# A change to a kernel

A Trainium2 kernel in raw Bass. Each change is traced through the code before it is run; then its result is given, and at the end why.

## The inputs

From the reference program:

~~~python
kernel_name = 'mk_conv_seq_d4_conv_nchw128_73e15d'
~~~

The reference program's inputs, by name, type and shape:

~~~text
x: float32 [4, 128, 64, 64]
L0_conv_gn_w: float32 [128]
L0_conv_gn_b: float32 [128]
L0_conv_qkv_w: float32 [384, 128]
L0_conv_qkv_b: float32 [384]
L0_conv_proj_w: float32 [128, 128]
L0_conv_proj_b: float32 [128]
L1_conv_bias0: float32 [128]
L1_conv_w: float32 [128, 128, 3, 3]
L1_conv_gamma: float32 [128]
L1_conv_beta: float32 [128]
L1_conv_bias1: float32 [128]
L1_conv_alpha: float32 [128]
L1_conv_bias2: float32 [128]
L2_conv_ln_g: float32 [128]
L2_conv_ln_b: float32 [128]
L2_conv_W_in: float32 [128, 512]
L2_conv_b_in: float32 [512]
L2_conv_conv_w: float32 [256, 4]
L2_conv_conv_b: float32 [256]
L2_conv_W_x: float32 [256, 40]
L2_conv_dt_w: float32 [8, 256]
L2_conv_dt_b: float32 [256]
L2_conv_A_log: float32 [256, 16]
L2_conv_D: float32 [256]
L2_conv_W_out: float32 [256, 128]
L2_conv_b_out: float32 [128]
L3_conv_qkv_w: float32 [384, 128]
L3_conv_o1_w: float32 [128, 128]
L3_conv_o2_w: float32 [128, 128]
L3_conv_kln_w: float32 [8, 1, 16]
L3_conv_kln_b: float32 [8, 1, 16]
L3_conv_vln_w: float32 [8, 1, 16]
L3_conv_vln_b: float32 [8, 1, 16]
~~~

## The kernel

This version passes the check below. Parts that the changes do not touch are left out, as marked.

~~~python
from contextlib import ExitStack, contextmanager
import concourse.bass as bass
from concourse import mybir
F32 = mybir.dt.float32
F16 = mybir.dt.float16
BF16 = mybir.dt.bfloat16
ALU = mybir.AluOpType
ACT = mybir.ActivationFunctionType
AX = mybir.AxisListType
B, C, H, W = 4, 128, 64, 64
HW = H * W
N = B * HW
CH = 512
CPB = HW // CH
class Tally:
    def __init__(self, primed=0):
        self.n = primed
        self.loops = []
    def value(self, ahead=0):
        v = self.n + ahead
        for term in self.loops:
            v = term + v
        return v
    def next(self, ahead=0):
        self.n += 1
        return self.value(ahead)
@contextmanager
def counted_loop(eng, count, *tallies):
    before = [t.n for t, _ in tallies]
    with eng.Fori(0, count) as i:
        for t, k in tallies:
            t.loops.append(i * k)
        yield i
        for (t, k), n in zip(tallies, before):
            assert t.n - n == k, (t.n - n, k)
    for (t, k), n in zip(tallies, before):
        t.loops.pop()
        t.n = n + count * k
class Chain:
    def __init__(self, eng, sem):
        self.eng, self.sem, self.done = eng, sem, Tally()
    def step(self, ins):
        ins.then_inc(self.sem, 1)
        self.eng.wait_ge(self.sem, self.done.next())
GROUPS = 8
HEADS = 4
HD = C // HEADS
ET = HW // 128
PAIRS = ET // 2
DT = CH // 128
ABLK = DT * CPB
QBOUND = 4096.0
MROW = 32768.0
def setup_attention(nc, d, X, t):
    with ExitStack() as ctx:
        sem = lambda n: ctx.enter_context(nc.semaphore(n))
        sb = lambda n, s, dt=F32: ctx.enter_context(nc.sbuf_tensor(n, s, dt))
# ... lines 58 to 85 left out
        def _(dve):
            ch = Chain(dve, dve_step)
            for b in range(B):
                dve.wait_ge(x_in[b], 16)
                for k in range(CPB):
                    nc.vector.bn_stats(stats[:, b, k, :], X[:, b * HW + k * CH: b * HW + (k + 1) * CH]).then_inc(dve_step, 1)
                    ch.done.n += 1
                dve.wait_ge(dve_step, ch.done.value())
# ... lines 94 to 110 left out
            for b in range(B):
                xb = X[:, b * HW:(b + 1) * HW]
                nc.vector.tensor_scalar(xb, xb, grp[:, 6, b:b + 1], grp[:, 7, b:b + 1], ALU.mult, ALU.add).then_inc(dve_step, 1)
# ... lines 114 to 126 left out
            ch.step(nc.vector.tensor_copy(row[:], ps[0:1, 16:272]))
            ch.step(nc.vector.tensor_reduce(top[:, 0:1], row[:], AX.X, ALU.max))
            ch.step(nc.vector.tensor_scalar(top[:, 1:2], top[:, 0:1], 1e-3, 1.0 / QBOUND, ALU.max, ALU.mult))
            assert ch.done.n == V_TOP, ch.done.n
            dve.wait_ge(pe_step, 5)
# ... lines 132 to 138 stand in the diff
        @block.tensor
        def _(pe):
            pe.wait_ge(const_in, 16 * len(loads))
            pe.wait_ge(dve_step, V_STAT)
            nc.tensor.matmul(ps[:, 0:B], group_avg[:], cst[:, :, 0], start=True, stop=True).then_inc(pe_step, 1)
# ... lines 144 to 150 left out
            nc.tensor.matmul(ps[0:1, 144:272], bnd[:, 3:4], t.ident[:], start=True, stop=True).then_inc(pe_step, 1)
            pe.wait_ge(dve_step, V_TOP)
            nc.tensor.matmul(ps[:, 300:301], ones_row[:], top[:, 1:2], start=True, stop=True).then_inc(pe_step, 1)
            pe.wait_ge(dve_step, V_TOP + 1)
            nc.tensor.matmul(ps[:, 304:305], t.proj_w[:], vec[:, 2:3], start=True, stop=True).then_inc(pe_step, 1)
V_STAT = B * (CPB + 1)
V_DEV = V_STAT + 4
V_VAR = V_DEV + 1
# ... lines 159 to 164 stand in the diff
        sb = lambda n, s, dt=F32: ctx.enter_context(nc.sbuf_tensor(n, s, dt))
        pst = lambda n, s: ctx.enter_context(nc.psum_tensor(n, s, F32))
# ... lines 167 to 257 stand in the diff
                dve.wait_ge(m_step, ms.next())
                nc.vector.tensor_scalar(MC[:, :, 0], M4[:], -1.0 / MROW, None, ALU.mult).then_inc(m_step, 1)
                dve.wait_ge(m_step, ms.next())
                nc.vector.scalar_tensor_tensor(MC[:, :, 1], M4[:], -1.0 / MROW, MC[:, :, 0], ALU.mult, ALU.subtract).then_inc(m_cols, 1)
# ... lines 262 to 365 stand in the diff
                    m = nc.tensor.matmul(M[96:98, k * 128:(k + 1) * 128], MC[:, k, :], t.ident16[:], start=True, stop=True)
                m.then_inc(m_rows, 1)
            def pair_scores(h, c, j, i):
                if i == 0:
                    pe.wait_ge(exp_done, exf.next())
                e = 2 * j + i
# ... lines 372 to 408 stand in the diff
                        pe.wait_ge(xb_ready, xb.next())
                    for j in range(PAIRS):
                        share = [at[j][k * len(at[j]) // 3:(k + 1) * len(at[j]) // 3] for k in range(3)]
                        if len(at[j]) == 2:
# ... lines 413 to 461 stand in the diff
def binary_conv(nc, d, X):
    with ExitStack() as ctx:
        sem = lambda n: ctx.enter_context(nc.semaphore(n))
        sb = lambda n, s, dt=F32: ctx.enter_context(nc.sbuf_tensor(n, s, dt))
# ... lines 466 to 473 left out
        S = ctx.enter_context(nc.psum_tensor("conv_ps", [128, CPB, CH], F32))
        l1_in, edges, signed, wsigned = sem("l1_in"), sem("edges"), sem("signed"), sem("wsigned")
        cv_mm, cv_out, cv_stat, dve_step, act_step, relu_done, l1_done = (sem(n) for n in
# ... lines 477 to 489 left out
        def _(pe):
            pe.wait_ge(edges, 4)
            pe.wait_ge(wsigned, 1)
            for b in range(B):
                pe.wait_ge(signed, b + 1)
                for k in range(CPB):
                    if b > 0:
                        pe.wait_ge(cv_out, (b - 1) * CPB + k + 1)
# ... lines 498 to 503 left out
        def _(act):
            act.wait_ge(l1_in, 48)
            nc.scalar.activation(ws[:].rearrange("p a b -> p (a b)"), wt[:], ACT.Sign).then_inc(wsigned, 1)
            for b in range(B):
                nc.scalar.activation(XS[:, b, 1:H + 1, 1:W + 1], X[:, b * HW:(b + 1) * HW].rearrange("p (h w) -> p h w", h=H),
                                     ACT.Sign, bias=vec[:, 0:1]).then_inc(signed, 1)
# ... lines 510 to 514 left out
            for b in range(B):
                act.wait_ge(relu_done, 2 * b + 2)
                xb = X[:, b * HW:(b + 1) * HW]
                nc.scalar.activation(xb, xb, ACT.Identity, bias=v[:, 9:10]).then_inc(act_step, 1)
        @block.vector
        def _(dve):
# ... lines 521 to 539 left out
            for b in range(B + 1):
                if b < B:
                    xb = X[:, b * HW:(b + 1) * HW]
# ... lines 543 to 547 left out
                if b >= 1:
                    xb = X[:, (b - 1) * HW:b * HW]
# ... lines 550 to 554 left out
NW = W // WS
# ... lines 556 to 558 left out
NS = 16
SG = 2
GR = NS // SG
DTR = 8
# ... lines 563 to 566 left out
def mamba(nc, d, X):
    with ExitStack() as ctx:
        sem = lambda n: ctx.enter_context(nc.semaphore("l2_" + n))
        sb = lambda n, s, dt=F32: ctx.enter_context(nc.sbuf_tensor("l2_" + n, s, dt))
# ... lines 571 to 574 left out
        ident, avg, ones = sb("ident", [128, 128]), sb("avg", [128, 128]), sb("ones", [128, 128])
        Am = sb("A", [128, DH * NS])
        vec = sb("vec", [128, 22])
        with ExitStack() as c1:
            sb1 = lambda n, s, dt=F32: c1.enter_context(nc.sbuf_tensor("l2_" + n, s, dt))
# ... lines 580 to 603 left out
            def _(dve):
# ... lines 605 to 615 left out
                for h in range(DH):
                    ch.step(nc.vector.tensor_tensor(taps[:, h], w_in[:, h * 128:(h + 1) * 128].unsqueeze(1).to_broadcast([128, KC, 128]),
                                                    ps[:, h, :].rearrange("p (k c) -> p k c", k=KC), ALU.mult))
                    for t in range(KC):
                        before = vec[:, 2 + h:3 + h] if t == 0 else conv_bias[:, h, t - 1:t]
# ... lines 621 to 627 left out
        XC, ZS = sb("xc", [128, 2, DH, CH]), sb("z_silu", [128, 2, DH, CH])
# ... lines 629 to 636 left out
        PB, PC, PY, PF = pst("b_rows", [128, SG, CH]), pst("c_rows_ps", [128, SG, CH]), pst("y_acc", [128, DH, CH]), pst("front", [128, 2, CH])
# ... lines 638 to 640 left out
        var_ln, cv_mm, xc_done, z_mm, zs_done, bc_mm, bc_copied, split, dp_mm = (sem(n) for n in
            ("var_ln", "cv_mm", "xc_done", "z_mm", "zs_done", "bc_mm", "bc_copied", "split", "dp_mm"))
        abs_done, relu_done, exp_done, plus_done, ln_done, delta, dtx_done = (sem(n) for n in
            ("abs_done", "relu_done", "exp_done", "plus_done", "ln_done", "delta", "dtx_done"))
# ... lines 645 to 654 left out
        cols = lambda n: bass.ds(n * CH, CH)
# ... lines 656 to 730 left out
            def chunk(i, q, back, more):
                for g in range(GR):
                    if g == 2 and back:
                        project_out()
                    if g >= 2:
                        accumulate(g - 2)
                    elif back:
                        accumulate(GR - 2 + g)
                    if g < GR - 1:
                        if g != 5 or not more:
                            b_rows(g + 1, q)
                        c_rows(g + 1, q)
                    elif more:
                        spl.n += 5
                        pe.wait_ge(split, spl.value())
                        b_rows(0, 1 - q)
                        c_rows(0, 1 - q)
                    if more:
                        if g == 3 and back:
                            pe.wait_ge(ot_done, ad.next())
                        front(i + 1, 1 - q, g, q)
                state["first"] = False
                if not more:
                    ad.n += 1
# ... lines 755 to 815 left out
            def chunk(i, q, back, more):
                dlt.n += 3
                act.wait_ge(delta, dlt.value())
                decays(q, 0)
                for g in range(GR):
                    act.wait_ge(cb_mm, cbm.next())
                    act.wait_ge(hc_done, hcf.next())
                    nc.scalar.copy(CB[:, g % 2], PC[:]).then_inc(cb_done, 1)
                    if more and g == 5:
                        front(i + 1, 1 - q, 4)
                    if g < GR - 1:
                        decays(q, g + 1)
                    if g == 2 and back:
                        act.wait_ge(op_mm, opm.next())
                        nc.scalar.activation(windows(OT[:]), by_window(PF[:, 0, :]), ACT.Identity, bias=vec[:, 1:2]).then_inc(ot_done, 1)
                    if more and g < GR - 1 and g != 4:
                        front(i + 1, 1 - q, g)
                    if more and g == GR - 2:
                        front(i + 1, 1 - q, g + 1)
# ... lines 835 to 906 left out
            def chunk(i, q, back, more):
                dtxd.n += 1
                dve.wait_ge(dtx_done, dtxd.value())
                for g in range(GR):
                    dve.wait_ge(bb_mm, bbm.next())
                    dve.wait_ge(hc_done, hcf.next())
                    nc.vector.tensor_tensor(HB[:, g % 2], PB[:].unsqueeze(1).to_broadcast([128, DH, SG, CH]),
                                            DTX[:, q].unsqueeze(2).to_broadcast([128, DH, SG, CH]), ALU.mult).then_inc(b_done, 1)
                    if g == 3 and back:
                        residual(i - 1)
                    if more and 1 <= g < GR - 1:
                        front(i + 1, 1 - q, g - 1)
                    if g == GR - 1 and more:
                        front(i + 1, 1 - q, g)
                    dve.wait_ge(b_done, bd.next())
                    dve.wait_ge(da_done, da.next())
                    flat = lambda ap: ap.rearrange("p h k t -> p (h k t)")
                    nc.vector.tensor_tensor_scan(flat(HB[:, g % 2]), flat(DA[:, g % 2]), flat(HB[:, g % 2]), 0.0, ALU.mult, ALU.add).then_inc(scanned, 1)
                    if g == 1 and back:
                        gate(1 - q)
                    if more and g == GR - 2:
                        front(i + 1, 1 - q, g)
# ... lines 929 to 939 left out
            def chunk(i, q, back, more):
                for g in range(GR):
                    pool.wait_ge(scanned, scn.next())
                    pool.wait_ge(cb_done, cbd.next())
                    pool.wait_ge(acc_mm, accf.next())
                    nc.gpsimd.tensor_tensor(HC[:, g % 2], HB[:, g % 2], CB[:, g % 2].unsqueeze(1).to_broadcast([128, DH, SG, CH]), ALU.mult).then_inc(hc_done, 1)
                    hcd.n += 1
                    if g in PAIRED:
                        pool.wait_ge(hc_done, hcd.value())
                        nc.gpsimd.tensor_tensor(HC[:, g % 2, :, 0, :], HC[:, g % 2, :, 0, :], HC[:, g % 2, :, 1, :], ALU.add).then_inc(paired, 1)
# ... lines 950 to 952 left out
TILES = CH // 128
def linear_attention(nc, d, X, out):
    with ExitStack() as ctx:
        sem = lambda n: ctx.enter_context(nc.semaphore(n))
        sb = lambda n, s, dt=F32: ctx.enter_context(nc.sbuf_tensor(n, s, dt))
        kvw, qw, o1, o2, mask, ident = sb("kv_w", [128, 256]), sb("q_w3", [128, 128]), sb("o1_w", [128, 128]), sb("o2_w", [128, 128]), sb("kv_mask", [128, 128]), sb("ident3", [128, 128])
# ... lines 959 to 961 left out
        with ExitStack() as c1:
            sb1 = lambda n, s, dt=F32: c1.enter_context(nc.sbuf_tensor(n, s, dt))
            XB = sb1("x_batch3", [128, HW])
            SQ, KV = sb1("kv_sq", [128, 2, TILES * 256]), sb1("kv_norm", [128, 3, TILES * 256])
            st = sb1("kv_std", [128, 2, TILES * 16])
# ... lines 967 to 971 left out
            xb_ready, kv_mm, sq_done, ss_done, std_done, std_step, scaled, shifted, acc_mm, kvm_done, ai_mm, ai_done, g_mm, g_done, w_step = (
# ... lines 973 to 982 left out
            def _(pe):
                xb, sc, sh, gd, kd, ad = Tally(), Tally(), Tally(), Tally(), Tally(), Tally()
# ... lines 985 to 1068 left out
        U, R, O = sb("gelu_in", [128, 2, CH]), sb("mlp_sum", [128, 2, CH]), sb("out_tile", [128, 4, CH])
        PU, PO = ctx.enter_context(nc.psum_tensor("u_ps", [128, 2, CH], F32)), ctx.enter_context(nc.psum_tensor("o_ps", [128, 2, CH], F32))
        u_mm, u_done, o_mm, r_done, out_done = (sem("mlp_" + n) for n in ("u_mm", "u_done", "o_mm", "r_done", "out_done"))
        stored = [sem(f"mlp_stored{i}") for i in range(4)]
# ... lines 1073 to 1075 left out
        def _(pe):
            for n in range(NC + 1):
                if n < NC:
                    if n >= 2:
                        pe.wait_ge(u_done, n - 1)
                    nc.tensor.matmul(PU[:, n % 2, :], G[:, n // CPB, :], X[:, n * CH:(n + 1) * CH], start=True, stop=True).then_inc(u_mm, 1)
# ... lines 1082 to 1087 left out
        def _(act):
            for n in range(NC + 2):
# ... lines 1090 to 1094 left out
                if n >= 2:
# ... lines 1096 to 1099 left out
                    nc.scalar.activation(O[:, k % 4, :], R[:, k % 2, :], ACT.Gelu).then_inc(out_done, 1)
        @block.vector
        def _(dve):
            for n in range(NC):
# ... lines 1104 to 1106 left out
                nc.vector.tensor_tensor(R[:, n % 2, :], PO[:, n % 2, :], X[:, n * CH:(n + 1) * CH], ALU.add).then_inc(r_done, 1)
        @block.sync
        def _(sp):
            for n in range(NC):
                sp.wait_ge(out_done, n + 1)
                sp.dma_start(out[:, n // CPB, (n % CPB) * CH:(n % CPB + 1) * CH], O[:, n % 4, :]).then_inc(stored[n % 4], 16)
            for i in range(4):
                sp.wait_ge(stored[i], 16 * (NC // 4))
class Kept:
    pass
def program(nc, d, out):
    with ExitStack() as ctx:
        X = ctx.enter_context(nc.sbuf_tensor("x_all", [128, N], F32))
# ... lines 1120 to 1133 stand in the diff
            setup_attention(nc, d, X, t)
            attention(nc, X, t)
        binary_conv(nc, d, X)
        mamba(nc, d, X)
        linear_attention(nc, d, X, out)
def more_arrays(arrays, g, col, np):
# ... lines 1140 to 1147 left out
    arrays["l2_w_bcr"] = np.concatenate([np.tile(two(wx[:, DTR:]), (1, 1, 3)), two(wx[:, :DTR])], axis=2)
# ... lines 1149 to 1154 left out
    arrays["l2_onehot"] = np.tile(np.eye(2 * NS, dtype=np.float32), (3, 1))
# ... lines 1156 to 1160 left out
    for n in "wb":
        kn, vn = g("L3_conv_kln_" + n), g("L3_conv_vln_" + n)
        arrays["l3_ln" + n] = np.tile(np.concatenate([np.reshape(kn, (1, C)), np.reshape(vn, (1, C))], axis=1), (128, 1))
    arrays["l3_mask"] = np.kron(np.eye(H3), np.full((HC3, HC3), 1.0 / HW)).astype(np.float32)
def kernel(**inputs):
    import numpy as np
    import concourse.bacc as bacc
    from concourse.bass_utils import run_bass_kernel_spmd
    g = lambda n: np.asarray(inputs[n])
    col = lambda a: np.reshape(a, (-1, 1))
    arrays = {}
# ... lines 1172 to 1180 stand in the diff
    arrays["l0_vec"] = np.concatenate([col(g("L0_conv_gn_w")), col(g("L0_conv_gn_b")), col(wb[2 * C:]), col(g("L0_conv_proj_b")),
                                       col(wb[:C]), col(wb[C:2 * C]), col(wb[:C]), col(wb[:C])], axis=1)
    cg = C // GROUPS
    arrays["group_avg"] = np.kron(np.eye(GROUPS), np.full((cg, cg), 1.0 / cg)).astype(np.float32)
# ... lines 1185 to 1194 stand in the diff
    d = {}
    for name in arrays:
        arrays[name] = np.ascontiguousarray(arrays[name])
        d[name] = nc.dram_tensor("in_" + name, arrays[name].shape, mybir.dt.from_np(arrays[name].dtype), kind="ExternalInput").ap()
    out = nc.dram_tensor("out", (B, C, HW), F32, kind="ExternalOutput").ap()
    program(nc, d, out.rearrange("b c n -> c b n"))
    r = run_bass_kernel_spmd(nc, [{"in_" + k: v for k, v in arrays.items()}], core_ids=[0])
    return np.reshape(r.results[0]["out"], (B, C, H, W))
~~~

## The check

Each version is built for the chip and then run in the instruction-level simulator with its race detector on. The run must end, and the outputs must be finite and agree with the reference within bounds. A version can fail by a data race, a semaphore race, a deadlock, NaN or inf, wrong values, a read of memory that it has not written, or a refusal by the build. The simulator fills memory that was never written with NaN and refuses most reads of bytes that still belong to an earlier tile.

## Change 1, to the kernel above

~~~diff
--- before.py
+++ after.py
@@ -132,7 +132,9 @@
             ch.step(nc.vector.tensor_copy(t.qk_scale[:, 2:3], ps[:, 300:301]))
             ch.step(nc.vector.reciprocal(t.qk_scale[:, 0:1], t.qk_scale[:, 2:3]))
             ch.step(nc.vector.tensor_scalar(t.qk_scale[:, 1:2], t.qk_scale[:, 2:3], t.qk_scale[:, 2:3], float(C) ** -0.5, ALU.mult, ALU.mult))
-            ch.step(nc.vector.tensor_scalar(t.qk_b[:], t.qk_b[:], t.qk_scale[0:96, 0:1], None, ALU.mult))
+            ch.step(nc.vector.tensor_scalar(t.qk_b[:], t.qk_b[:], t.qk_scale[:, 0:1], None, ALU.mult))
+            qw = t.qk_w[:].rearrange("p h c -> p (h c)")
+            ch.step(nc.vector.tensor_scalar(qw, qw, t.qk_scale[:, 0:1], None, ALU.mult))
             dve.wait_ge(pe_step, 6)
             ch.step(nc.vector.tensor_tensor(t.out_b[:, 0:1], ps[:, 304:305], vec[:, 3:4], ALU.add))
             ch.step(nc.vector.tensor_copy(t.ident16[:], t.ident[:]))
@@ -159,6 +161,10 @@
 V_ABS = V_VAR + 4 + B + 5
 V_BND = V_ABS + 3
 V_TOP = V_BND + 3
+SLOTS = 11
+NP = 8
+SUMMED = [e for e in range(ET) if e % 3 != 2 or e >= 3 * (SLOTS - 1)]
+ADDS = len(SUMMED) - 1
 def attention(nc, X, t):
     with ExitStack() as ctx:
         sem = lambda n: ctx.enter_context(nc.semaphore(n))
@@ -167,91 +173,103 @@
         XB = sb("xn_batch", [128, HW])
         QS = [sb(f"q_stack{i}", [128, HW], F16) for i in range(2)]
         KS = [sb(f"k_stack{i}", [128, HW], F16) for i in range(2)]
-        VS, VN = sb("v_ones", [128, HEADS, ET, HD + 1]), sb("v_next", [128, HEADS, ET, HD + 1])
-        QK32 = sb("qk32", [96, 2, CH])
-        P = sb("probs", [128, 4, 2, CH])
+        VS, VN = sb("v_tiles", [128, HEADS, ET, HD]), sb("v_next", [128, ET, HD])
+        P = sb("probs", [128, NP, 2, CH])
+        PA = sb("prob_sums", [128, 2, CH])
         AO = sb("att_out", [128, HW])
-        OS = sb("out_sums", [128, CH])
-        RS, RD = sb("recip_rows", [128, CH]), sb("recip_diag", [128, DT, 128])
-        R4 = sb("recip", [128, DT])
+        OS, RS = sb("out_sums", [128, CH]), sb("recip_rows", [HD, CH])
         M8 = sb("block_max", [128, DT, CPB])
         M4 = sb("row_max", [128, DT])
         MC = sb("max_cols", [128, DT, 2], F16)
         S, A, O, M = pst("scores", [128, 4, CH]), pst("ring", [128, 2, CH]), pst("out_acc", [128, CH]), pst("misc", [128, CH])
-        xb_ready, ready, v_ready = sem("xb_ready"), sem("l0_ready"), sem("v_ready")
-        ring_mm, ring_free, split_done = sem("ring_mm"), sem("ring_free"), sem("split_done")
+        xb_ready, ready, primed, v_ready = sem("xb_ready"), sem("l0_ready"), sem("l0_primed"), sem("v_ready")
+        ring_mm, ring_free, prep_mm, hi_done, lo_done = sem("ring_mm"), sem("ring_free"), sem("prep_mm"), sem("hi_done"), sem("lo_done")
         m_step, m_cols, m_rows, m_ready = sem("m_step"), sem("m_cols"), sem("m_rows"), sem("m_ready")
-        b_mm, exp_done, pv_done, o_copied = sem("b_mm"), sem("exp_done"), sem("pv_done"), sem("o_copied")
-        den_mm, den_step, rb_mm, rb_copied, num_mm, ao_done = sem("den_mm"), sem("den_step"), sem("rb_mm"), sem("rb_copied"), sem("num_mm"), sem("ao_done")
+        b_mm, exp_done, pv_done, sum_done, o_copied = sem("b_mm"), sem("exp_done"), sem("pv_done"), sem("sum_done"), sem("o_copied")
+        fin_mm, ln_step, rs_done, ao_done = sem("fin_mm"), sem("ln_step"), sem("rs_done"), sem("ao_done")
         pj_mm, pj_done = sem("pj_mm"), sem("pj_done")
         block = ctx.enter_context(nc.Block())
         LAST = CPB - 1
         cols = lambda c: bass.ds(c * CH, CH)
         rows = lambda h: slice(HD * h, HD * h + HD)
+        last_of = lambda p: max(i for i, e in enumerate(SUMMED) if e // 2 <= p)
+        slot_of = lambda p: (2 * p + 1) // 3
+        slot_at = {3: 0, 4: 1, 6: 2, 7: 3, 9: 4, 10: 5, 12: 6, 13: 7, 15: 8}
+        slot_late = {0: 9, 2: 10}
+        COPY, FIN, RECIP, NUM, PROJ, ADD, PREP, HI, LO, ROWS_AT = 2, 4, 5, 6, 7, 8, 9, 10, 11, PAIRS - 1
         def ring(h, c, more):
             at = [[] for _ in range(PAIRS)]
-            follows = h < HEADS - 1 or more
-            prep = [("prep", 0), ("prep", 1)] if follows else []
-            peak = [("max", n) for n in range(ABLK)] if c < LAST or follows else []
-            vals = [("v", g) for g in range(ET // 4)] if (h, c) == (HEADS - 1, 0) and more else []
-            if c < LAST:
-                todo, first = vals + peak, 0
-                for where, p in zip((6, 18), prep):
-                    todo.insert(where, p)
-            else:
-                at[0] += prep
-                todo, first = peak, 2
-            span = PAIRS - 2 - first
-            for i, what in enumerate(todo):
-                at[first + i * span // len(todo)].append(what)
+            if c < LAST or h < HEADS - 1 or more:
+                for n in range(ABLK):
+                    at[n * (PAIRS - 2) // ABLK].append(("max", n))
+            if (h, c) == (HEADS - 1, 0) and more:
+                for g in range(ET // 4):
+                    at[4 + g].append(("v", g))
             return at
         ringed = lambda h, c, more: sum(len(x) for x in ring(h, c, more))
+        prepped = lambda h, more: h < HEADS - 1 or more
         RING = sum(ringed(h, c, True) for h in range(HEADS) for c in range(CPB))
         CHUNKS = HEADS * CPB
-        DEN, RB, NUM, PROJ, ROWS_AT = 2, 4, 6, 8, PAIRS - 1
         def batches(eng, batch, tallies):
             with counted_loop(eng, B - 1, *tallies) as b:
                 batch(b, True)
             batch(B - 1, False)
-        def heads(eng, chunk, more, tallies):
+        def heads(eng, chunk, tallies):
             for h in range(HEADS):
-                chunk(h, 0, (h - 1, LAST) if h > 0 else None)
-                with counted_loop(eng, LAST - 1, *tallies(h)) as turn:
-                    chunk(h, turn + 1, (h, turn))
-                chunk(h, LAST, (h, LAST - 1))
+                chunk(h, 0, 0, (h - 1, LAST) if h > 0 else None)
+                with counted_loop(eng, (LAST - 1) // 2, *[(x, 2 * k) for x, k in tallies(h)]) as turn:
+                    chunk(h, turn * 2 + 1, 1, (h, turn * 2))
+                    chunk(h, turn * 2 + 2, 0, (h, turn * 2 + 1))
+                chunk(h, LAST, 1, (h, LAST - 1))
+        is_last = lambda c: isinstance(c, int) and c == LAST
         @block.gpsimd
         def _(pool):
-            for i, (what, v) in enumerate(((VN[:, :, :, HD:HD + 1], 1.0), (KS[0][96:128, :], MROW), (KS[1][96:128, :], MROW), (OS[:], 1.0))):
+            for i, (what, v) in enumerate(((KS[0][96:128, :], MROW), (KS[1][96:128, :], MROW))):
                 nc.gpsimd.memset(what, v).then_inc(ready, 1)
                 pool.wait_ge(ready, i + 1)
+            pool.wait_ge(primed, 1)
+            ex, pv, sm = Tally(2), Tally(SLOTS), Tally(ADDS)
+            def batch(b, more):
+                def chunk(h, c, q, before):
+                    for i, e in enumerate(SUMMED[1:]):
+                        if i == 0:
+                            pool.wait_ge(pv_done, pv.value())
+                        if i == 0 or e // 2 != SUMMED[i] // 2:
+                            pool.wait_ge(exp_done, ex.value(e // 2 + 1))
+                        if i > 0:
+                            pool.wait_ge(sum_done, sm.value())
+                        src = lambda k: P[:, (k // 2) % NP, k % 2, :]
+                        nc.gpsimd.tensor_tensor(PA[:, q, :], src(0) if i == 0 else PA[:, q, :], src(e), ALU.add).then_inc(sum_done, 1)
+                        sm.n += 1
+                    ex.n += PAIRS
+                    pv.n += SLOTS
+                heads(pool, chunk, lambda h: [(ex, PAIRS), (pv, SLOTS), (sm, ADDS)])
+            batches(pool, batch, [(ex, PAIRS * CHUNKS), (pv, SLOTS * CHUNKS), (sm, ADDS * CHUNKS)])
         @block.vector
         def _(dve):
-            for s, k in ((ring_free, 2), (exp_done, 2), (pv_done, 4), (o_copied, 1), (pj_done, 1)):
-                nc.vector.memset(R4[:, 0:1], 0.0).then_inc(s, k)
+            for s, k in ((ring_free, 2), (exp_done, 2), (pv_done, 2 * SLOTS), (sum_done, ADDS), (o_copied, 1), (pj_done, 1), (primed, 1)):
+                nc.vector.memset(M4[:, 0:1], 0.0).then_inc(s, k)
                 dve.wait_ge(s, k)
-            dve.wait_ge(ready, 4)
-            rmm, rfr, split = Tally(), Tally(2), Tally()
-            ms, mr, dm, ds_, nm, pj, pjd = Tally(), Tally(), Tally(), Tally(), Tally(), Tally(), Tally()
-            def entry(what, nh, nc_, c):
+            dve.wait_ge(ready, 2)
+            rmm, rfr, ppm, hid = Tally(), Tally(2), Tally(), Tally()
+            ms, mr, rsd, pj, pv = Tally(), Tally(), Tally(), Tally(), Tally(2 * SLOTS)
+            def entry(what):
                 kind, n = what
                 bank = A[:, rmm.n % 2, :]
                 dve.wait_ge(ring_mm, rmm.next())
                 if kind == "max":
-                    nc.vector.reduce_max(M8[:, n // CPB, n % CPB:n % CPB + 1], bank, AX.X).then_inc(ring_free, 1)
-                elif kind == "v":
-                    nc.vector.tensor_copy(VN[:, :, 4 * n:4 * n + 4, 0:HD].rearrange("p h t c -> p t h c"),
-                                          bank.rearrange("p (t h c) -> p t h c", t=4, h=HEADS)).then_inc(ring_free, 1)
+                    nc.vector.reduce_max(M8[:, n % DT, n // DT:n // DT + 1], bank, AX.X).then_inc(ring_free, 1)
                 else:
-                    st, lo = ((QS, slice(32, 64)), (KS, slice(64, 96)))[n]
-                    st = st[c[0] % 2]
-                    nc.vector.tensor_scalar(QK32[:, n, :], bank[0:96], t.qk_scale[0:96, 0:1], t.qk_b[:, 2 * c[0] + n:2 * c[0] + n + 1],
-                                            ALU.mult, ALU.add).then_inc(ring_free, 1)
-                    dve.wait_ge(ring_free, rfr.value(1))
-                    nc.vector.tensor_copy(st[0:96, cols(c[1])], QK32[:, n, :]).then_inc(split_done, 1)
-                    dve.wait_ge(split_done, split.next())
-                    nc.vector.tensor_tensor(st[lo, cols(c[1])], QK32[lo, n, :], st[lo, cols(c[1])], ALU.subtract).then_inc(split_done, 1)
-                    dve.wait_ge(split_done, split.next())
+                    quad = bank.rearrange("p (t h c) -> p t h c", t=4, h=HEADS)
+                    nc.vector.tensor_copy(VS[:, 0:HEADS - 1, 4 * n:4 * n + 4, :].rearrange("p h t c -> p t h c"), quad[:, :, 0:HEADS - 1, :])
+                    nc.vector.tensor_copy(VN[:, 4 * n:4 * n + 4, :], quad[:, :, HEADS - 1, :]).then_inc(ring_free, 1)
                 rfr.n += 1
+            def split_low(h, c):
+                dve.wait_ge(prep_mm, ppm.next())
+                dve.wait_ge(hi_done, hid.next())
+                qs, ks = QS[h % 2], KS[h % 2]
+                nc.vector.scalar_tensor_tensor(qs[64:96, cols(c)], M[0:32, :], t.qk_b[0:32, h:h + 1], qs[0:32, cols(c)], ALU.add, ALU.subtract)
+                nc.vector.scalar_tensor_tensor(ks[32:64, cols(c)], M[64:96, :], t.qk_b[64:96, h:h + 1], ks[64:96, cols(c)], ALU.add, ALU.subtract).then_inc(lo_done, 1)
             def row_max(nh, nc_):
                 dve.wait_ge(ring_free, rfr.value())
                 nc.vector.reduce_max(M4[:], M8[:], AX.X).then_inc(m_step, 1)
@@ -262,104 +280,116 @@
                 dve.wait_ge(m_rows, mr.next())
                 nc.vector.tensor_copy(QS[nh % 2][96:98, cols(nc_)], M[96:98, :]).then_inc(m_ready, 1)
             def finish(j, b, h, c):
-                if j == DEN:
-                    dve.wait_ge(den_mm, dm.next())
-                    nc.vector.reciprocal(R4[:], M[:, 0:DT]).then_inc(den_step, 1)
-                    dve.wait_ge(den_step, ds_.next())
-                    nc.vector.tensor_tensor(RD[:], t.ident[:].unsqueeze(1).to_broadcast([128, DT, 128]), R4[:].unsqueeze(2).to_broadcast([128, DT, 128]),
-                                            ALU.mult).then_inc(den_step, 1)
-                    ds_.n += 1
                 if j == NUM:
-                    dve.wait_ge(num_mm, nm.next())
-                    nc.vector.tensor_tensor(AO[rows(h), cols(c)], M[rows(h), :], RS[rows(h), :], ALU.mult).then_inc(ao_done, 1)
-                if j == PROJ and h == HEADS - 1:
+                    dve.wait_ge(rs_done, rsd.next())
+                    nc.vector.tensor_tensor(AO[rows(h), cols(c)], M[0:HD, :], RS[:], ALU.mult).then_inc(ao_done, 1)
+                if j == ADD and h == HEADS - 1:
                     dve.wait_ge(pj_mm, pj.next())
                     xc = X[:, bass.ds(b * HW + c * CH, CH)]
                     nc.vector.scalar_tensor_tensor(xc, M[:], t.out_b[:, 0:1], xc, ALU.add, ALU.add).then_inc(pj_done, 1)
-                    pjd.n += 1
             def batch(b, more):
-                def chunk(h, c, before):
+                def chunk(h, c, q, before):
                     at = ring(h, c if isinstance(c, int) else 1, more)
-                    last = isinstance(c, int) and c == LAST
+                    last = is_last(c)
                     nxt = ((h + 1) % HEADS, 0) if last else (h, c + 1)
                     for j in range(PAIRS):
                         for what in at[j]:
-                            entry(what, *nxt, ((h + 1) % HEADS, c))
+                            if what == ("v", 0):
+                                dve.wait_ge(pv_done, pv.value())
+                            entry(what)
                         if before:
                             finish(j, b, *before)
-                        if j == ROWS_AT and (not last or h < HEADS - 1 or more):
+                        if j == LO and prepped(h, more):
+                            split_low((h + 1) % HEADS, c)
+                        if j == ROWS_AT and (not last or prepped(h, more)):
                             row_max(*nxt)
+                    pv.n += SLOTS
                     if last and h == HEADS - 2 and more:
                         nc.vector.tensor_copy(XB[:], X[:, bass.ds((b + 1) * HW, HW)]).then_inc(xb_ready, 1)
-                heads(dve, chunk, more, lambda h: [(rmm, ringed(h, 1, more)), (rfr, ringed(h, 1, more)), (split, 4 if h < HEADS - 1 or more else 0), (ms, 2), (mr, 1),
-                                                   (dm, 1), (ds_, 2), (nm, 1), (pj, int(h == HEADS - 1)), (pjd, int(h == HEADS - 1))])
-                for j in (DEN, NUM, PROJ):
+                heads(dve, chunk, lambda h: [(rmm, ringed(h, 1, more)), (rfr, ringed(h, 1, more)), (ppm, int(prepped(h, more))), (hid, int(prepped(h, more))),
+                                             (ms, 2), (mr, 1), (rsd, 1), (pj, int(h == HEADS - 1)), (pv, SLOTS)])
+                for j in (NUM, ADD):
                     finish(j, b, HEADS - 1, LAST)
                 if more:
-                    nc.vector.tensor_copy(VS[:], VN[:]).then_inc(v_ready, 1)
+                    nc.vector.tensor_copy(VS[:, HEADS - 1], VN[:]).then_inc(v_ready, 1)
             nc.vector.tensor_copy(XB[:], X[:, 0:HW]).then_inc(xb_ready, 1)
             for g in range(ET // 4):
-                entry(("v", g), 0, 0, None)
+                entry(("v", g))
             for c in range(CPB):
-                for n in range(2):
-                    entry(("prep", n), 0, 0, (0, c))
+                split_low(0, c)
             for n in range(ABLK):
-                entry(("max", n), 0, 0, None)
+                entry(("max", n))
             dve.wait_ge(ring_free, rfr.value())
-            nc.vector.tensor_copy(VS[:], VN[:]).then_inc(v_ready, 1)
+            nc.vector.tensor_copy(VS[:, HEADS - 1], VN[:]).then_inc(v_ready, 1)
             row_max(0, 0)
-            batches(dve, batch, [(rmm, RING), (rfr, RING), (split, 4 * CHUNKS), (ms, 2 * CHUNKS), (mr, CHUNKS), (dm, CHUNKS), (ds_, 2 * CHUNKS),
-                                 (nm, CHUNKS), (pj, CPB), (pjd, CPB)])
+            batches(dve, batch, [(rmm, RING), (rfr, RING), (ppm, CHUNKS), (hid, CHUNKS), (ms, 2 * CHUNKS), (mr, CHUNKS), (rsd, CHUNKS), (pj, CPB),
+                                 (pv, SLOTS * CHUNKS)])
         @block.scalar
         def _(act):
-            act.wait_ge(ready, 4)
-            bm, pv_free, rb, ofr = Tally(), Tally(), Tally(), Tally()
+            act.wait_ge(ready, 2)
+            act.wait_ge(primed, 1)
+            bm, pv, sm, fin, lns, ppm = Tally(), Tally(2 * SLOTS), Tally(ADDS), Tally(), Tally(), Tally()
+            nc.scalar.preload_act_table_set("natural_log_exp_and_others")
+            def split_high(h, c):
+                act.wait_ge(prep_mm, ppm.next())
+                qs, ks = QS[h % 2], KS[h % 2]
+                bias = lambda r: t.qk_b[r, h:h + 1]
+                for dst, r in ((qs[0:64, cols(c)], slice(0, 64)), (ks[64:96, cols(c)], slice(64, 96)), (ks[0:32, cols(c)], slice(96, 128))):
+                    e = nc.scalar.activation(dst, M[r, :], ACT.Identity, bias=bias(r))
+                e.then_inc(hi_done, 1)
             def copy_sums():
-                act.wait_ge(pv_done, ofr.next())
-                nc.scalar.copy(OS[0:HD + 1, :], O[0:HD + 1, :])
-                nc.scalar.copy(OS[64:64 + HD + 1, :], O[64:64 + HD + 1, :]).then_inc(o_copied, 1)
-            def copy_recip(h):
-                act.wait_ge(rb_mm, rb.next())
-                nc.scalar.copy(RS[rows(h), :], M[rows(h), :]).then_inc(rb_copied, 1)
+                act.wait_ge(pv_done, pv.value())
+                nc.scalar.copy(OS[0:97, :], O[0:97, :]).then_inc(o_copied, 1)
+            def reciprocal():
+                act.wait_ge(fin_mm, fin.next())
+                nc.scalar.activation(RS[:], M[HD:2 * HD, :], ACT.Ln).then_inc(ln_step, 1)
+                act.wait_ge(ln_step, lns.next())
+                nc.scalar.activation(RS[:], RS[:], ACT.Exp, scale=-1.0).then_inc(rs_done, 1)
             def batch(b, more):
-                def chunk(h, c, before):
+                def chunk(h, c, q, before):
                     for j in range(PAIRS):
+                        if j % 2 == 0:
+                            p = (j + 1) % NP + (NP if j < NP else 0)
+                            act.wait_ge(pv_done, pv.value(slot_of(p) + 1 - (SLOTS if j < NP else 0)))
+                            act.wait_ge(sum_done, sm.value(last_of(p) - (ADDS if j < NP else 0)))
                         act.wait_ge(b_mm, bm.next())
-                        act.wait_ge(pv_done, pv_free.next())
-                        nc.scalar.activation(P[:, j % 4, :, :], S[:, 2 * (j % 2):2 * (j % 2) + 2, :], ACT.Exp,
+                        nc.scalar.activation(P[:, j % NP, :, :], S[:, 2 * (j % 2):2 * (j % 2) + 2, :], ACT.Exp,
                                              scale=t.qk_scale[:, 1:2]).then_inc(exp_done, 1)
-                        if before and j == 0:
-                            act.wait_ge(pv_done, pv_free.value(3))
-                            nc.scalar.copy(OS[0:HD + 1, :], O[0:HD + 1, :])
-                            nc.scalar.copy(OS[64:64 + HD + 1, :], O[64:64 + HD + 1, :]).then_inc(o_copied, 1)
-                        if before and j == RB:
-                            copy_recip(before[0])
-                heads(act, chunk, more, lambda h: [(bm, PAIRS), (pv_free, PAIRS), (rb, 1)])
-                act.wait_ge(pv_done, pv_free.value(4))
-                nc.scalar.copy(OS[0:HD + 1, :], O[0:HD + 1, :])
-                nc.scalar.copy(OS[64:64 + HD + 1, :], O[64:64 + HD + 1, :]).then_inc(o_copied, 1)
-                copy_recip(HEADS - 1)
-            batches(act, batch, [(bm, PAIRS * CHUNKS), (pv_free, PAIRS * CHUNKS), (rb, CHUNKS)])
+                        if before and j == COPY:
+                            copy_sums()
+                        if before and j == RECIP:
+                            reciprocal()
+                        if j == HI and prepped(h, more):
+                            split_high((h + 1) % HEADS, c)
+                    pv.n += SLOTS
+                    sm.n += ADDS
+                heads(act, chunk, lambda h: [(bm, PAIRS), (pv, SLOTS), (sm, ADDS), (fin, 1), (lns, 1), (ppm, int(prepped(h, more)))])
+                copy_sums()
+                reciprocal()
+            for c in range(CPB):
+                split_high(0, c)
+            batches(act, batch, [(bm, PAIRS * CHUNKS), (pv, SLOTS * CHUNKS), (sm, ADDS * CHUNKS), (fin, CHUNKS), (lns, CHUNKS), (ppm, CHUNKS)])
         @block.tensor
         def _(pe):
-            pe.wait_ge(ready, 4)
-            xb, vr, rfr, rix, spl, mc, mrd = Tally(), Tally(), Tally(), Tally(), Tally(), Tally(), Tally()
-            exf, exd, ocf, oc, dsd, rbc, aod, pjd = Tally(), Tally(2), Tally(), Tally(1), Tally(), Tally(), Tally(), Tally(1)
-            def entry(what, nh, nc_, c):
+            pe.wait_ge(ready, 2)
+            pe.wait_ge(primed, 1)
+            xb, vr, rfr, lod, mc, mrd = Tally(), Tally(), Tally(), Tally(), Tally(), Tally()
+            exf, ex, sm, oc, aod, pjd = Tally(), Tally(2), Tally(ADDS), Tally(1), Tally(), Tally(1)
+            def entry(what, nh, nc_):
                 kind, n = what
                 bank = A[:, rfr.n % 2, :]
                 pe.wait_ge(ring_free, rfr.next())
                 if kind == "max":
-                    m = nc.tensor.matmul(bank, QS[nh % 2][0:96, bass.ds(nc_ * CH + (n // CPB) * 128, 128)],
-                                         KS[nh % 2][0:96, (n % CPB) * CH:(n % CPB + 1) * CH], start=True, stop=True)
-                elif kind == "v":
+                    m = nc.tensor.matmul(bank, QS[nh % 2][0:96, bass.ds(nc_ * CH + (n % DT) * 128, 128)],
+                                         KS[nh % 2][0:96, (n // DT) * CH:(n // DT + 1) * CH], start=True, stop=True)
+                else:
                     for k in range(4):
                         e = 4 * n + k
                         m = nc.tensor.matmul(bank[:, k * 128:(k + 1) * 128], XB[:, e * 128:(e + 1) * 128], t.v_w[:], start=True, stop=True)
-                else:
-                    m = nc.tensor.matmul(bank[0:96], t.qk_w[:, c[0], n, :], XB[:, cols(c[1])], start=True, stop=True)
-                    spl.n += 2
                 m.then_inc(ring_mm, 1)
+            def prep(h, c):
+                nc.tensor.matmul(M[:], t.qk_w[:, h, :], XB[:, cols(c)], start=True, stop=True).then_inc(prep_mm, 1)
+                lod.n += 1
             def max_rows():
                 pe.wait_ge(m_cols, mc.next())
                 for k in range(DT):
@@ -372,37 +402,31 @@
                 m = nc.tensor.matmul(S[:, 2 * (j % 2) + i, :], KS[h % 2][0:98, e * 128:(e + 1) * 128], QS[h % 2][0:98, cols(c)], start=True, stop=True)
                 if i == 1:
                     m.then_inc(b_mm, 1)
-            def pair_out(h, j, i):
-                if i == 0:
-                    pe.wait_ge(exp_done, exd.next())
-                    if j == 0:
-                        pe.wait_ge(o_copied, ocf.next())
-                m = nc.tensor.matmul(O[64 * i:64 * i + HD + 1, :], VS[:, h, 2 * j + i, :], P[:, j % 4, i, :],
-                                     start=(j == 0), stop=(j == PAIRS - 1))
-                if i == 1:
-                    m.then_inc(pv_done, 1)
+            def slot(k, h, q, ago):
+                first, final = k == 0, k == SLOTS - 1
+                if first:
+                    pe.wait_ge(o_copied, oc.value())
+                if final:
+                    pe.wait_ge(sum_done, sm.value(ADDS - ago * ADDS))
+                e = 3 * k
+                pe.wait_ge(exp_done, ex.value((e + 1 if final else e + 2) // 2 + 1 - ago * PAIRS))
+                prob = lambda e: P[:, (e // 2) % NP, e % 2, :]
+                for g in range(2 if final else 3):
+                    nc.tensor.matmul(O[HD * g:HD * g + HD, :], VS[:, h, e + g, :], prob(e + g), start=first, stop=(k == SLOTS - 1 - g // 2))
+                nc.tensor.matmul(O[96:97, :], t.ones[:, 0:1], PA[:, q, :] if final else prob(e + 2), start=first, stop=final).then_inc(pv_done, 1)
             def finish(j, h, c):
-                if j == DEN:
-                    pe.wait_ge(o_copied, oc.next())
-                    for k in range(DT):
-                        m = nc.tensor.matmul(M[:, k:k + 1], OS[0:97, k * 128:(k + 1) * 128], t.sel[0:97, 1, 0:1], start=True, stop=True)
-                    m.then_inc(den_mm, 1)
-                if j == RB:
-                    dsd.n += 2
-                    pe.wait_ge(den_step, dsd.value())
-                    nc.tensor.matmul(M[rows(h), :], t.ones[:, 0:HD], RD[:].rearrange("p k c -> p (k c)"), start=True, stop=True).then_inc(rb_mm, 1)
-                if j == NUM:
-                    pe.wait_ge(rb_copied, rbc.next())
-                    nc.tensor.matmul(M[rows(h), :], t.sel[0:97, 0, :], OS[0:97, :], start=True, stop=True).then_inc(num_mm, 1)
+                if j == FIN:
+                    pe.wait_ge(o_copied, oc.value())
+                    nc.tensor.matmul(M[0:2 * HD, :], t.sel[:], OS[0:97, :], start=True, stop=True).then_inc(fin_mm, 1)
                     aod.n += 1
                 if j == PROJ and h == HEADS - 1:
                     pe.wait_ge(ao_done, aod.value())
                     nc.tensor.matmul(M[:], t.proj_w[:], AO[:, cols(c)], start=True, stop=True).then_inc(pj_mm, 1)
                     pjd.n += 1
             def batch(b, more):
-                def chunk(h, c, before):
+                def chunk(h, c, q, before):
                     at = ring(h, c if isinstance(c, int) else 1, more)
-                    last = isinstance(c, int) and c == LAST
+                    last = is_last(c)
                     nxt = ((h + 1) % HEADS, 0) if last else (h, c + 1)
                     pe.wait_ge(m_ready, mrd.next())
                     if h == HEADS - 1 and isinstance(c, int) and c == 0 and more:
@@ -413,49 +437,63 @@
                             share = [at[j][:1], [], at[j][1:]]
                         def entries(k):
                             for what in share[k]:
-                                if what == ("max", 0) and last:
-                                    pe.wait_ge(split_done, spl.value())
-                                entry(what, *nxt, ((h + 1) % HEADS, c))
-                        out = (h, j - 1) if j >= 1 else (before[0], PAIRS - 1) if before else None
+                                if what == ("max", ABLK - DT) and last:
+                                    pe.wait_ge(lo_done, lod.value())
+                                entry(what, *nxt)
                         pair_scores(h, c, j, 0)
                         entries(0)
                         pair_scores(h, c, j, 1)
                         entries(1)
-                        if j == ROWS_AT and (not last or h < HEADS - 1 or more):
-                            if before:
-                                pe.wait_ge(ao_done, aod.value())
-                            if not before or before[0] == HEADS - 1:
+                        if j == ROWS_AT and (not last or prepped(h, more)):
+                            if prepped(h, more):
+                                pe.wait_ge(lo_done, lod.value())
+                            elif before:
                                 pe.wait_ge(pj_done, pjd.value())
                             max_rows()
-                        if out:
-                            pair_out(*out, 0)
-                            pair_out(*out, 1)
-                        else:
-                            pe.wait_ge(v_ready, vr.next())
+                        if j in slot_late and before:
+                            slot(slot_late[j], before[0], 1 - q, 1)
+                        if j == COPY and before:
+                            oc.n += 1
+                        if j in slot_at:
+                            if not before and j == 3:
+                                pe.wait_ge(v_ready, vr.next())
+                            slot(slot_at[j], h, q, 0)
                         entries(2)
                         if before:
                             finish(j, *before)
-                heads(pe, chunk, more, lambda h: [(rfr, ringed(h, 1, more)), (spl, 4 if h < HEADS - 1 or more else 0), (mc, 1), (mrd, 1), (exf, PAIRS), (exd, PAIRS),
-                                                  (ocf, 1), (oc, 1), (dsd, 2), (rbc, 1), (aod, 1), (pjd, int(h == HEADS - 1))])
-                pair_out(HEADS - 1, PAIRS - 1, 0)
-                pair_out(HEADS - 1, PAIRS - 1, 1)
-                pe.wait_ge(pj_done, pjd.value())
+                        if j == PREP and prepped(h, more):
+                            if before:
+                                pe.wait_ge(ao_done, aod.value())
+                                if before[0] == HEADS - 1:
+                                    pe.wait_ge(pj_done, pjd.value())
+                            prep((h + 1) % HEADS, c)
+                    ex.n += PAIRS
+                    sm.n += ADDS
+                heads(pe, chunk, lambda h: [(rfr, ringed(h, 1, more)), (lod, int(prepped(h, more))), (mc, 1), (mrd, 1), (exf, PAIRS), (ex, PAIRS), (sm, ADDS),
+                                            (oc, 1), (aod, 1), (pjd, int(h == HEADS - 1))])
+                for j in sorted(slot_late):
+                    slot(slot_late[j], HEADS - 1, 1, 1)
+                oc.n += 1
                 if more:
                     pe.wait_ge(m_ready, mrd.value(1))
-                for j in (DEN, RB, NUM, PROJ):
+                else:
+                    pe.wait_ge(pj_done, pjd.value())
+                for j in (FIN, PROJ):
                     finish(j, HEADS - 1, LAST)
+                pe.wait_ge(pj_done, pjd.value())
             pe.wait_ge(xb_ready, xb.next())
             for g in range(ET // 4):
-                entry(("v", g), 0, 0, None)
+                entry(("v", g), 0, 0)
             for c in range(CPB):
-                for n in range(2):
-                    entry(("prep", n), 0, 0, (0, c))
-            pe.wait_ge(split_done, spl.value())
+                if c > 0:
+                    pe.wait_ge(lo_done, lod.value())
+                prep(0, c)
+            pe.wait_ge(lo_done, lod.value())
             for n in range(ABLK):
-                entry(("max", n), 0, 0, None)
+                entry(("max", n), 0, 0)
             max_rows()
-            batches(pe, batch, [(xb, 1), (vr, 1), (rfr, RING), (spl, 4 * CHUNKS), (mc, CHUNKS), (mrd, CHUNKS), (exf, PAIRS * CHUNKS), (exd, PAIRS * CHUNKS),
-                                (ocf, CHUNKS), (oc, CHUNKS), (dsd, 2 * CHUNKS), (rbc, CHUNKS), (aod, CHUNKS), (pjd, CPB)])
+            batches(pe, batch, [(xb, 1), (vr, 1), (rfr, RING), (lod, CHUNKS), (mc, CHUNKS), (mrd, CHUNKS), (exf, PAIRS * CHUNKS), (ex, PAIRS * CHUNKS),
+                                (sm, ADDS * CHUNKS), (oc, CHUNKS), (aod, CHUNKS), (pjd, CPB)])
 PAD = H + 2
 ROWS = CH // W
 TAPS = 9
@@ -1120,14 +1158,14 @@
         with ExitStack() as l0:
             sb = lambda n, s, dt=F32: l0.enter_context(nc.sbuf_tensor(n, s, dt))
             t = Kept()
-            t.qk_w = sb("qk_w", [128, HEADS, 2, 96])
+            t.qk_w = sb("qk_w", [128, HEADS, 128])
             t.qk_full = sb("qk_full", [128, 256])
             t.v_w = sb("v_w", [128, 128])
             t.proj_w = sb("proj_w", [128, 128])
-            t.qk_b = sb("qk_b", [96, 2 * HEADS])
+            t.qk_b = sb("qk_b", [128, HEADS])
             t.ident = sb("ident", [128, 128])
             t.ident16 = sb("ident16", [128, 128], F16)
-            t.sel = sb("sel", [97, 2, HD])
+            t.sel = sb("sel", [97, 2 * HD])
             t.ones = sb("ones_sq", [128, HD])
             t.qk_scale = sb("qk_scale", [128, 4])
             t.out_b = sb("out_b", [128, 1])
@@ -1172,9 +1210,9 @@
     arrays["x"] = np.reshape(g("x"), (B, C, HW)).transpose(1, 0, 2)
     w, wb = g("L0_conv_qkv_w"), g("L0_conv_qkv_b")
     wq = np.reshape(w[:2 * C], (2, HEADS, HD, C)).transpose(3, 1, 0, 2)
-    arrays["qk_w"] = np.tile(wq[:, :, :, None, :], (1, 1, 1, 3, 1)).reshape(C, HEADS, 2, 3 * HD)
-    bq = np.reshape(wb[:2 * C], (2, HEADS, HD)).transpose(2, 1, 0)
-    arrays["qk_b"] = np.tile(bq[None], (3, 1, 1, 1)).reshape(3 * HD, 2 * HEADS)
+    arrays["qk_w"] = np.repeat(wq[:, :, :, None, :], 2, axis=3).reshape(C, HEADS, 4 * HD)
+    bq = np.reshape(wb[:2 * C], (2, HEADS, HD)).transpose(0, 2, 1)
+    arrays["qk_b"] = np.repeat(bq[:, None], 2, axis=1).reshape(4 * HD, HEADS)
     arrays["qk_full"] = w[:2 * C].T
     arrays["v_w"] = w[2 * C:].T
     arrays["proj_w"] = g("L0_conv_proj_w").T
@@ -1185,10 +1223,10 @@
     arrays["ones_row"] = np.ones((1, 128), np.float32)
     arrays["ones"] = np.ones((128, HD), np.float32)
     arrays["ident"] = np.eye(128, dtype=np.float32)
-    sel = np.zeros((97, 2, HD), np.float32)
-    for half in (0, 64):
-        sel[half:half + HD, 0, :] = np.eye(HD)
-        sel[half + HD, 1, :] = 1.0
+    sel = np.zeros((97, 2 * HD), np.float32)
+    for i in range(3):
+        sel[HD * i:HD * i + HD, 0:HD] = np.eye(HD)
+    sel[96, HD:] = 1.0
     arrays["sel"] = sel
     more_arrays(arrays, g, col, np)
     nc = bacc.Bacc("TRN2", target_bir_lowering=False, num_devices=1)
~~~

### Trace

1. The diff, in order.
   - Setup: `qk_b` is scaled on 128 partitions, and `qk_w` is now scaled in place.
   - Constants: `SLOTS=11`, `NP=8`, `SUMMED`, `ADDS`.
   - Buffers: `VS`, `VN`, `P` (8 pairs), `PA`, `RS[HD,CH]`; `QK32`, `RD`, `R4` go.
   - Semaphores: `primed`, `prep_mm`, `hi_done`, `lo_done`, `sum_done`, `fin_mm`, `ln_step`, `rs_done`.
   - `heads` runs two chunks per turn with parity `q`.
   - GpSimd sums probabilities into `PA`.
   - Vector: direct `VS` writes, `split_low`, new `finish`.
   - Scalar: `split_high`, `copy_sums`, Ln/Exp reciprocal, table preload.
   - Tensor: `prep` into bank M, `slot` into bank O, new `finish`.
   - Host: `qk_w`, `qk_b`, `sel` relaid.

2. Setup: is the scaling still single? The old entry computed `bank*scale + qk_b`. The new one uses scaled weights plus the scaled bias, hence equal. The extra `ch.step` follows the V_TOP assertion, and the last printed PE wait is V_TOP+1, which precedes it. The line that awaits the `qk_w` load is left out.

3. Layout: M holds q,q,k,k in four quadrants. `qs[0:64]` is high q, `qs[64:96]` low q; `ks[0:32]` and `ks[64:96]` are high k, `ks[32:64]` low k. The product is hi·hi + hi·lo + lo·hi. Each `scalar_tensor_tensor` has one PSUM input, and its SBUF inputs share a start quadrant (0 or 64). Legal.

4. Which probabilities does the denominator hold? SUMMED has 32−10=22 members, so ADDS=21. Slots 0..9 add e=2,5,..,29 through the ones column; slot 10 adds PA, covering the remaining 22. Numerators: slots 0..9 take e=0..29, and slot 10 takes 30 and 31. Every tile is counted once. Group g=2 stops at k=9, since 10−2//2=9.

5. O has four open groups, on quadrants 0, 32, 64 and 96. The Trainium skill's PSUM page says `first_mm` clears the bank only on the quadrants written, so the starts do not disturb one another.

6. Parity: c=0 has q=0; turns 0..2 give c=1,2 / 3,4 / 5,6 with q=1,0; c=7 has q=1. Late slots use `1 - q`, and the end of a batch uses 1. The tallies double (`2 * k`), matching two chunks.

7. Can `P` be overwritten too early? For j=0, p=9: the old pairs 8 and 9. slot_of(9)=6, so at chunk n the wait is 22+11n+7−11. For j=6, p=15, slot 10: 22+11n, all earlier slots. For j=8, p=1, slot 1: 22+11n+2. j=14 gives p=7, slot 5, issued by PE at j=10. `last_of(1)`=2 adds cover e=0,1,3; `last_of(15)`=21 gives 21+21n. Odd j is covered, because p names the later pair. In chunk 0 the waits for j < 8 are met by the primed 22 and 21.

8. `PA`: GpSimd at chunk n waits for pv_done ≥ 11+11n, exactly the end of chunk n−2, the last reader of that parity. Each in-place add waits for the previous `sum_done`. Slot 10 waits for 21+21n, all sums of the previous chunk.

9. Are slots issued after their exps without a cycle? Slot 0 at j=3 needs pair 1; slot 8 at j=15 needs pair 13, already required by scores 15; slot 9 at the next j=0 needs pair 14. Scalar `copy_sums` at j=2 awaits slot 10, which PE issues at its own j=2. Slot 0 then awaits `o_copied` 1+n before clearing O. The first chunk meets the primed 1. No loop forms.

10. Bank M through a chunk: `m_ready` at the start, FIN at 4, Ln read at 5, AO read at 6, PROJ at 7 after `ao_done`, add at 8, PREP at 9 after `ao_done` and `pj_done`, HI at 10, LO at 11 after `hi_done`, rows at 15 after `lo_done`. In the final batch at (3,0) there is no PREP, and `pj_done` does not cover the AO read of head 2. Is that read open against `max_rows`? `max_rows` first waits `m_cols`, which Vector raises after AO in its FIFO and through the `m_step` waits. Closed.

11. M at a batch end: with `more`, PE waits `mrd.value(1)`, the last row copy, before FIN. Without it, PE waits `pj_done`. A closing `pj_done` wait protects the next batch.

12. Ring: 32 max entries per chunk plus 8 v entries, both even, so `n % 2` banks stay aligned in both engines. ABLK−DT=28 falls at j=28·14//32=12. PE there waits for the `lo_done` of the PREP at j=9; Vector reaches LO at j=11 after its own ring entries, and Scalar supplies `hi_done` at j=10, whose exp needs scores and slot 2, already issued, and GpSimd's sums through pair 3. Earlier key chunks were awaited at each ROWS_AT. No deadlock.

13. `VS`: the v entries at (3,0), j=4 onward overwrite heads 0..2. Vector first waits 22+11n, so every slot of chunk (2,7) is done; slot 10 was issued at PE j=2. Head 3 is copied from `VN` after the batch-end finish, whose chain is pv_done, o_copied, fin_mm, rs_done. PE awaits `v_ready` at j=3 of (0,0). `VN` writes are closed by the `ring_free` wait.

14. `XB`: Vector recopies after chunk (2,7), having met `prep_mm` at LO; PE awaits `xb_ready` at (3,0). QS/KS of the other parity were last read by head h−1, before the PREP on the same queue, and the Trainium skill's TensorE page says matmuls complete in program order.

15. Tallies per full batch: oc is 31 in chunks plus 1 at the end; fin, lns, rsd and aod are 32; pj is 7+1=8; pv 352; ppm, hid and lod 32. All match `batches`. Priming waits for each increment, and `primed` comes last, so other engines cannot raise those counters early.

16. Finish: `sel` yields the numerator in M[0:32] and the denominator, broadcast, in M[32:64]. exp(−ln d) is finite for positive d. RS on partitions 0..31 matches M[0:32]. OS[0:97] is wholly written from O[0:97].

17. Space per partition: removed 33792+4096+16384+2048 = 56320; added 16384+4096+32768+4096 = 57344. `qk_w` shrinks by 1024, so growth is about zero. PSUM stays at 4+2+1+1 banks.

18. Weighing: no fault was met. The riskiest new access is Scalar's overwrite of `P` while GpSimd and PE read it, closed by the two waits under `if j % 2 == 0`. What remains is the preload builder call and the unseen `qk_w` load wait. The forecast is a pass.

Verdict before the run: it passes the check (chance of passing: 84 in 100).

### Result

The version passed the check. It also gave the right result on a Trainium2 chip.

## Why change 1 passed

A near version failed with a semaphore race:

~~~text
SemaphoreRace: DVE (I-4584) waits for semaphore $109 l0_ready >= 1, which can be met by Pool (I-222) (incremented it to 1) and also by DVE (I-4582) (incremented it to 2): on hardware the wait may pass after either.
~~~

From that version to this one:

~~~diff
--- before.py
+++ after.py
@@ -183,5 +183,5 @@
         MC = sb("max_cols", [128, DT, 2], F16)
         S, A, O, M = pst("scores", [128, 4, CH]), pst("ring", [128, 2, CH]), pst("out_acc", [128, CH]), pst("misc", [128, CH])
-        xb_ready, ready, v_ready = sem("xb_ready"), sem("l0_ready"), sem("v_ready")
+        xb_ready, ready, primed, v_ready = sem("xb_ready"), sem("l0_ready"), sem("l0_primed"), sem("v_ready")
         ring_mm, ring_free, prep_mm, hi_done, lo_done = sem("ring_mm"), sem("ring_free"), sem("prep_mm"), sem("hi_done"), sem("lo_done")
         m_step, m_cols, m_rows, m_ready = sem("m_step"), sem("m_cols"), sem("m_rows"), sem("m_ready")
@@ -228,5 +228,5 @@
                 nc.gpsimd.memset(what, v).then_inc(ready, 1)
                 pool.wait_ge(ready, i + 1)
-            pool.wait_ge(ready, 3)
+            pool.wait_ge(primed, 1)
             ex, pv, sm = Tally(2), Tally(SLOTS), Tally(ADDS)
             def batch(b, more):
@@ -248,8 +248,8 @@
         @block.vector
         def _(dve):
-            for s, k in ((ring_free, 2), (exp_done, 2), (pv_done, 2 * SLOTS), (sum_done, ADDS), (o_copied, 1), (pj_done, 1), (ready, 1)):
+            for s, k in ((ring_free, 2), (exp_done, 2), (pv_done, 2 * SLOTS), (sum_done, ADDS), (o_copied, 1), (pj_done, 1), (primed, 1)):
                 nc.vector.memset(M4[:, 0:1], 0.0).then_inc(s, k)
                 dve.wait_ge(s, k)
-            dve.wait_ge(ready, 3)
+            dve.wait_ge(ready, 2)
             rmm, rfr, ppm, hid = Tally(), Tally(2), Tally(), Tally()
             ms, mr, rsd, pj, pv = Tally(), Tally(), Tally(), Tally(), Tally(2 * SLOTS)
@@ -327,5 +327,6 @@
         @block.scalar
         def _(act):
-            act.wait_ge(ready, 3)
+            act.wait_ge(ready, 2)
+            act.wait_ge(primed, 1)
             bm, pv, sm, fin, lns, ppm = Tally(), Tally(2 * SLOTS), Tally(ADDS), Tally(), Tally(), Tally()
             nc.scalar.preload_act_table_set("natural_log_exp_and_others")
@@ -371,5 +372,6 @@
         @block.tensor
         def _(pe):
-            pe.wait_ge(ready, 3)
+            pe.wait_ge(ready, 2)
+            pe.wait_ge(primed, 1)
             xb, vr, rfr, lod, mc, mrd = Tally(), Tally(), Tally(), Tally(), Tally(), Tally()
             exf, ex, sm, oc, aod, pjd = Tally(), Tally(2), Tally(ADDS), Tally(1), Tally(), Tally(1)
~~~

The start-up handshake is the fragile place. Vector primes the counters, and the other engines must not pass before it finishes. Here `ready` is raised only by Pool's two memsets, each followed by `pool.wait_ge(ready, i + 1)`. Vector raises `primed` once, last in its priming loop. Tensor and Scalar wait for both; Pool waits for `primed`; Vector waits for `ready` at 2.

The near version put Vector's last priming increment on `ready` too, with nothing ordering it against Pool's. Its `dve.wait_ge(s, k)` became a wait for `l0_ready >= 1`. The message names that wait (I-4584), which Pool (I-222) or Vector's own I-4582 could meet. The total of 3 was sound, but value 1 did not identify its writer. By the same code, Pool's intermediate waits were ambiguous too, though the message names only Vector's. The message shows the rule at work: a wait is refused when it can also be met by an increment that it did not count and that is ordered neither after the wait nor after the increments that it counted.

Elsewhere, `P` reuse is held by the `pv_done` and `sum_done` waits under `if j % 2 == 0`, and `PA` reuse by Pool's `pv_done` wait at 11+11n. The change gave the right result on the chip. The near version on a chip: not run. Vector's memsets only touch `M4[:, 0:1]` as carriers of increments, and the final waits for 3 needed all three increments, so harm there is unclear.

The trace in hindsight. The forecast was right. Step 15 decided the start-up: each priming increment is waited for and `primed` comes last. It did not add that `ready` now has Pool as its only writer, which is what the near version lacked. Steps 7, 8 and 9 closed the reuse of `P`, `PA` and O; recounted, 22 summed tiles, 21 adds, 11+11n, 21+21n and 352 all hold. Step 17's 56320 and 57344 bytes also hold. Step 2 rested partly on the left-out `qk_w` load wait, and step 18 left the table preload call open; the pass shows that the build took the call and that the check found no fault in the load ordering.

To carry over. When a change makes one engine prime counters for others, check that no intermediate wait on a start-up semaphore can be met by unordered increments from two engines, even if the final total needs them all.
